# A change to a kernel

A Trainium2 kernel in raw Bass. Each change is traced through the code before it is run; then its result is given, and at the end why.

## The inputs

The reference program's inputs, by name, type and shape:

~~~text
L0_attn_x: float32 [2, 1024, 128]
L0_attn_Wq: float32 [128, 128]
L0_attn_Wk: float32 [128, 128]
L0_attn_Wv: float32 [128, 128]
L0_attn_Wo: float32 [128, 128]
L0_attn_lambda_q1: float32 [4]
L0_attn_lambda_k1: float32 [4]
L0_attn_lambda_q2: float32 [4]
L0_attn_lambda_k2: float32 [4]
L0_attn_subln_g: float32 [8]
L0_ffn_ln_w: float32 [128]
L0_ffn_Wg: float32 [128, 8]
L0_ffn_bg: float32 [8]
L0_ffn_W1a: float32 [8, 128, 512]
L0_ffn_b1a: float32 [8, 512]
L0_ffn_W1b: float32 [8, 128, 512]
L0_ffn_b1b: float32 [8, 512]
L0_ffn_W2: float32 [8, 512, 128]
L0_ffn_b2: float32 [8, 128]
L1_attn_attention_mask: int32 [4, 256]
L1_attn_ln_attn_g: float32 [128]
L1_attn_ln_attn_b: float32 [128]
L1_attn_Wq: float32 [128, 128]
L1_attn_bq: float32 [128]
L1_attn_Wk: float32 [128, 128]
L1_attn_bk: float32 [128]
L1_attn_Wv: float32 [128, 128]
L1_attn_bv: float32 [128]
L1_attn_ln_conv_g: float32 [128]
L1_attn_ln_conv_b: float32 [128]
L1_attn_conv_w: float32 [128, 32, 4]
L1_attn_conv_b: float32 [128]
L1_attn_ln_boom_g: float32 [128]
L1_attn_ln_boom_b: float32 [128]
L1_attn_Wb: float32 [512, 128]
L1_attn_bb: float32 [512]
L1_attn_Wu: float32 [128, 512]
L1_attn_bu: float32 [128]
L1_ffn_router_w: float32 [128, 16]
L1_ffn_router_b: float32 [16]
L1_ffn_w_gate: float32 [16, 128, 176]
L1_ffn_w_up: float32 [16, 128, 176]
L1_ffn_w_down: float32 [16, 176, 128]
L1_ffn_sw_gate: float32 [128, 176]
L1_ffn_sw_up: float32 [128, 176]
L1_ffn_sw_down: float32 [176, 128]
~~~

## The kernel

This version passes the check below. Parts that the changes do not touch are left out, as marked.

~~~python
import math
from contextlib import ExitStack
import concourse.bass as bass
from concourse import mybir
F32 = mybir.dt.float32
BF16 = mybir.dt.bfloat16
I32 = mybir.dt.int32
U32 = mybir.dt.uint32
ALU = mybir.AluOpType
ACT = mybir.ActivationFunctionType
AX = mybir.AxisListType.X
P = 128
NB, S = 2, 1024
N = NB * S
NT = N // P
QT = S // P
C = 512
NC = N // C
TPC = C // P
NH, HD = 16, 4
VD = 2 * HD + 1
NG = NB * 8
GB = 3
# ... lines 24 to 34 left out
CREDIT = 3
STEPS = 16
# ... lines 37 to 42 stand in the diff
CR = 3
CP = -(-CAP // CR)
CAPN = CP * CR
CAPS = CR * P
SLOTS = E1 * CAPS
RW = P + 2
EB = 4
R_B1A, R_B1B, R_BB, R_BQKV = 0, 4 * E0, 8 * E0, 8 * E0 + 4
R_GB = R_BQKV + 3
R_LNW, R_SUBLN = R_GB + 6, R_GB + 7
R_N = R_SUBLN + 1
# ... lines 54 to 57 left out
def program(nc, ctx, a, out):
    def sb(name, shape, dt=F32):
        return ctx.enter_context(nc.sbuf_tensor(name, shape, dt))
    def sem(name):
        return ctx.enter_context(nc.semaphore(name))
    ident = sb("ident", [P, P])
# ... lines 64 to 67 left out
    X = sb("X", [P, NT, P])
    XS = sb("XS", [P, NT, P])
    empty = XS[:].rearrange("p t d -> p (t d)")[:, 0:CR * RW]
    zeros = XS[:].rearrange("p t d -> p (t d)")[:, N - 2 * N // 4:N]
    XT = sb("XT", [P, N])
    TMP = sb("TMP", [P, N])
# ... lines 74 to 83 left out
    VC = sb("VC", [P, R_N])
# ... lines 85 to 89 left out
    cw = sb("cw", [P, 32, 4])
    w3 = sb("w3", [P, 3, P])
    wb = sb("wb", [P, 4, P])
    wu = sb("wu", [P, 4, P])
    rows = sb("rows", [P, 2, P])
    rw = sb("rw", [P, E1])
    rbb = sb("rbb", [P, E1])
    rev1 = sb("rev1", [P, E1])
# ... lines 98 to 103 stand in the diff
    swd = sb("swd", [FT, 2, P])
    with ExitStack() as first:
        def sa(name, shape, dt=F32):
            return first.enter_context(nc.sbuf_tensor(name, shape, dt))
# ... lines 108 to 126 left out
    L0 = sb("L0", [P, NT, E0])
    La = sb("La", [P, NT, E1])
    Lb = sb("Lb", [P, NT, E1])
# ... lines 130 to 148 stand in the diff
    wbt = sb("wbt", [P, 4, P])
# ... lines 150 to 165 stand in the diff
    XET = sb("XET", [P, 2, CR, CP])
    oid = sb("oid", [P, EB, CR], I32)
    slotw = sb("slotw", [P, EB, CR])
    HS = sb("HS", [FT, 2, C])
    H = sb("H", [FT, 2, 2, C])
    YE = KF[:, 0:EB * CR * P].rearrange("p (b r d) -> p b r d", b=EB, r=CR)
    YG = G[:].rearrange("p u f c -> p (u f c)").rearrange("p (t k d) -> p t k d", k=2, d=P)
    SM = [ctx.enter_context(nc.psum_tensor(f"SM{i}", [P, 2 * C], F32)) for i in range(2)]
    ST = [ctx.enter_context(nc.psum_tensor(f"ST{i}", [P, C], F32)) for i in range(3)]
    PV = ctx.enter_context(nc.psum_tensor("PVp", [P, C], F32))
    BK = [SM[0][:, 0:C], SM[0][:, C:2 * C], SM[1][:, 0:C], SM[1][:, C:2 * C],
          ST[0][:, :], ST[1][:, :], ST[2][:, :], PV[:, :]]
# ... lines 178 to 183 stand in the diff
        "in_w", "in_tab", "in_v", "in_ffn", "in_mix", "in_moe"))
    km_zeroed, pv_zeroed = sem("km_zeroed"), sem("pv_zeroed")
    const_set = sem("const_set")
    dve_step = sem("dve_step")
# ... lines 188 to 204 left out
    tok_ready = sem("tok_ready")
    tr_ready, tr_taken = sem("tr_ready"), sem("tr_taken")
    mo_ready, mo_taken = sem("mo_ready"), sem("mo_taken")
    fm_ready = sem("fm_ready")
# ... lines 209 to 218 stand in the diff
    lg_ready, prob_exp, prob_sub = sem("lg_ready"), sem("prob_exp"), sem("prob_sub")
    sel_ready, pos_ready = sem("sel_ready"), sem("pos_ready")
    idx_ready, scattered, zeroed = sem("idx_ready"), sem("scattered"), sem("zeroed")
# ... lines 222 to 224 left out
    xi_ready, rows_weighed = sem("xi_ready"), sem("rows_weighed")
    yg_loaded = [sem(f"yg_loaded{c}") for c in range(NC)]
# ... lines 227 to 231 left out
    result_ready, stored = sem("result_ready"), sem("stored")
# ... lines 233 to 243 left out
    def _(sp):
# ... lines 245 to 286 left out
        for r, n in ((R_BQKV, "bq"), (R_BQKV + 1, "bk"), (R_BQKV + 2, "bv"), (R_GB, "ln_conv_g"),
                     (R_GB + 1, "ln_conv_b"), (R_GB + 2, "ln_attn_g"), (R_GB + 3, "ln_attn_b"),
                     (R_GB + 4, "ln_boom_g"), (R_GB + 5, "ln_boom_b"), (R_LNW, "ln_w")):
            sp.dma_start(VR[r:r + 1, :], a[n].unsqueeze(0)).then_inc(in_v, 16)
# ... lines 291 to 294 left out
        sp.dma_start(bg0[:], a["bg"].partition_broadcast(P)).then_inc(in_ffn, 16)
        sp.dma_start(rev0[:], a["rev0"].partition_broadcast(P)).then_inc(in_ffn, 16)
        sp.dma_start(b2[:], a["b2"]).then_inc(in_ffn, 16)
        sp.dma_start(cw[:], a["conv_w"]).then_inc(in_mix, 16)
        for j, n in enumerate(("mWq", "mWk", "mWv")):
            sp.dma_start(w3[:, j, :], a[n]).then_inc(in_mix, 16)
        sp.dma_start(wb[:], a["Wb"].rearrange("(f p) d -> p f d", p=P)).then_inc(in_mix, 16)
        sp.dma_start(wu[:], a["Wu"].rearrange("d (f p) -> d f p", p=P)).then_inc(in_mix, 16)
        sp.dma_start(rows[:, 0, :], a["conv_b"].partition_broadcast(P)).then_inc(in_mix, 16)
# ... lines 304 to 309 stand in the diff
        sp.dma_start(swg[:, 0, :], a["sw_gate"]).then_inc(in_moe, 16)
        sp.dma_start(swg[:, 1, :], a["sw_up"]).then_inc(in_moe, 16)
        sp.dma_start(swd[:], a["sw_down"].rearrange("(f p) d -> p f d", p=FT)).then_inc(in_moe, 16)
        sp.dma_start(xslots.rearrange("(e p r) d -> p e (r d)", e=E1, p=P),
                     empty.unsqueeze(1).to_broadcast([P, E1, CR * RW])).then_inc(zeroed, 16)
# ... lines 315 to 317 left out
                load_group(u, i * GB + (GB + u))
        sp.wait_ge(pv_step, (NG - GB) * STEPS + CREDIT)
# ... lines 320 to 336 stand in the diff
            sp.dma_start(wd1[:, b, :, :],
                         a["w_down"][bass.ds(e, 1)].rearrange("e (f p) d -> p (e f) d", p=FT)).then_inc(w1_loaded[b], 16)
        def load_slots1(b, e):
            xr = xslots.rearrange("(e p r) d -> e p (r d)", e=E1, p=P)[bass.ds(e, 1), 0:CP]
            sp.dma_start(XE[0:CP, b, :, :].rearrange("p r d -> p (r d)"),
# ... lines 342 to 348 stand in the diff
            for b in range(EB):
                sp.wait_ge(h_done, i * (2 * EB) + (2 * NC + 2 * b + 4))
                load_slots1(b, i * EB + (EB + b))
                sp.wait_ge(ye_ready, i * EB + (b + 1))
# ... lines 353 to 362 stand in the diff
            sp.dma_start(ov[:, t:t + 4, :], XS[:, t:t + 4, :]).then_inc(stored, 16)
        sp.wait_ge(stored, 16 * NT // 4)
    @block.gpsimd
    def _(pool):
# ... lines 367 to 377 left out
        for j in range(2 * NC):
            c, w = divmod(j, 2)
            pool.wait_ge(part1_ready, j + 1)
            pool.tensor_tensor(parts[:, w, 2, C * c:C * (c + 1)], ra[:, j % 4, :], parts[:, w, 1, C * c:C * (c + 1)],
                               ALU.subtract).then_inc(parts_ready, 1)
# ... lines 383 to 386 left out
        flat = orows.rearrange("r d -> (r d)").rearrange("(p c) -> p c", p=P)
# ... lines 388 to 414 stand in the diff
                pool.sem_inc(rows_weighed, 1)
                for r in range(CR):
                    pool.indirect_dma_start(
                        orows[:, :], bass.IndirectOffsetOnAxis(ap=oid[0:CP, b, r:r + 1].bitcast(U32), axis=0),
                        YE[0:CP, b, r, :], None, bounds_check=2 * N - 1, oob_is_err=False).then_inc(y_scattered[b], 16)
    @block.tensor
    def _(pe):
# ... lines 422 to 470 left out
        def group(g, u, round_, last):
            v = (u + 1) % GB
            pos = 0
# ... lines 474 to 494 left out
            for s in range(STEPS):
# ... lines 496 to 501 left out
                if todo:
                    max_scores(v, k, pos, g)
                    k, pos, todo = k + 1, pos + 1, todo - 1
# ... lines 505 to 507 left out
                while todo:
                    max_scores(v, k, pos, g)
                    k, pos, todo = k + 1, pos + 1, todo - 1
# ... lines 511 to 551 left out
        for n, c in enumerate(SEQ_ORDER):
            turn(1, n, c, lambda t: XS[:, t, :], c)
# ... lines 554 to 606 stand in the diff
                t = TPC * c + k
# ... lines 608 to 663 left out
        def route1(c):
            pe.wait_ge(fm_ready, 5 * NC + c + 1)
            for k in range(TPC):
# ... lines 667 to 673 stand in the diff
                route1(c - 1)
# ... lines 675 to 687 left out
            ins.then_inc(shared_ready, 1)
# ... lines 689 to 697 stand in the diff
            if c:
                shared_down(c - 1)
        shared_down(NC - 1)
        def turn1(b, loads, e):
            pe.wait_ge(slots_loaded[b], loads)
# ... lines 703 to 706 left out
        def gate_up1(b, loads, e):
            pe.wait_ge(w1_loaded[b], loads)
# ... lines 709 to 739 left out
    def _(act):
        chain = Chain(act, act_step)
# ... lines 742 to 784 left out
        def turned(r, n, c, dst, scale=None, shift=None, bank0=0):
# ... lines 786 to 796 left out
        def deviation(c, second=None):
# ... lines 798 to 800 left out
            if second is not None:
                e, bias = second
                act.activation(std[:, 1, t], mv[:, t, 1], ACT.Sqrt, bias=bias, scale=1.0 + e)
            act.activation(std[:, 0, t], mv[:, t, 1], ACT.Sqrt, bias=eps5[:]).then_inc(std_ready, 1)
        def norm_stage(r, order, dst, scale=None, shift=None, bank0=0, second=None, after=None):
# ... lines 806 to 816 left out
        act.activation(rden[:, 0:NT * NH], ssq[:], ACT.Sqrt, bias=eps5[:],
                       scale=1.0 / (2 * HD)).then_inc(std_ready, 1)
        for n, c in enumerate(SEQ_ORDER):
            turned(0, n, c, xt)
# ... lines 821 to 841 stand in the diff
                   VC[:, R_GB + 0:R_GB + 1], VC[:, R_GB + 1:R_GB + 2], second=(EPS, eps55[:]))
        def take_qkv(c):
            for w in range(3):
                j = 3 * c + w
                act.wait_ge(qkv_ready, j + 1)
                act.activation((QF, KF, VF)[w][:, C * c:C * (c + 1)], BK[4 + j % 4], ACT.Identity,
                               bias=VC[:, R_BQKV + w:R_BQKV + w + 1]).then_inc(qkv_taken, 1)
        norm_stage(3, chunks, xt, VC[:, R_GB + 2:R_GB + 3], VC[:, R_GB + 3:R_GB + 4], after=take_qkv)
        norm_stage(4, chunks, xt, VC[:, R_GB + 4:R_GB + 5], VC[:, R_GB + 5:R_GB + 6], 4)
        for c in range(NC):
            if c >= 2:
                act.wait_ge(mo_ready, 4 * NC + c - 1)
            for f in range(4):
                j = 4 * c + f
                act.wait_ge(up_ready, j + 1)
                act.activation(G[:, c % 2, f, :], BK[j % 4], ACT.Gelu, bias=VC[:, R_BB + f:R_BB + f + 1]).then_inc(gelu_done, 1)
# ... lines 858 to 872 left out
        def weigh1(b, uses, e):
            act.wait_ge(ye_ready, e + 1)
            act.wait_ge(y_scattered[b], uses * (16 * CR) + 16)
            for r in range(CR):
                ins = act.activation(YE[0:CP, b, r, :], BK[4 + b % 2][0:CP, P * r:P * (r + 1)], ACT.Copy,
                                     scale=slotw[0:CP, b, r:r + 1])
# ... lines 879 to 891 left out
    def _(dve):
        chain = Chain(dve, dve_step)
        dve.memset(PV[:], 0.0).then_inc(pv_zeroed, 1)
        dve.wait_ge(in_w, 16 * 2)
        for w in range(2):
            scale = HD ** -0.5 if w == 0 else 1.0
            dve.tensor_scalar(wq2[:, 2 * w, :], wqkv[:, w, :], scale, None, ALU.mult)
            src = wqkv[:, w, :].rearrange("p (h t) -> p h t", t=2)
            dst = wq2[:, 2 * w + 1, :].rearrange("p (h t) -> p h t", t=2)
# ... lines 901 to 960 left out
        def group(g, u):
            v, k, pos = (u + 1) % GB, 0, 0
            for s in range(STEPS):
# ... lines 964 to 966 left out
                for _ in range(MAX_PER_STEP[s]):
                    take_max(v, k, pos, g)
                    k, pos = k + 1, pos + 1
# ... lines 970 to 1011 left out
        def norm(src, outs, order, prepare=None, double=False):
            def begin(c):
                if prepare is not None:
                    prepare(c)
                for t in tiles(c):
                    ins = dve.bn_stats(stats[:, t, :], src[:, t, :])
                chain(ins)
                for t in tiles(c):
                    ins = dve.bn_aggr(mv[:, t, :], stats[:, t, :])
                ins.then_inc(var_ready, 1)
            def finish(c):
                norms[0] += 1
                dve.wait_ge(std_ready, norms[0])
                ts = slice(TPC * c, TPC * (c + 1))
                w = 2 if double else 1
                chain(dve.reciprocal(rstd[:, 0:w, ts], std[:, 0:w, ts]))
                for dst, which, signal in outs:
                    for t in tiles(c):
                        ins = dve.tensor_scalar(dst[:, t, :], src[:, t, :], mv[:, t, 0:1], rstd[:, which, t:t + 1],
                                                ALU.subtract, ALU.mult)
                    if signal is None:
                        chain(ins)
                    else:
                        ins.then_inc(signal, 1)
            for n, c in enumerate(order):
                begin(c)
                if n:
                    finish(order[n - 1])
            finish(order[NC - 1])
# ... lines 1041 to 1045 left out
        def row(v_, n=NT):
            return v_.unsqueeze(1).to_broadcast([P, n, v_.shape[-1]])
        def each(v_, e):
            return v_.unsqueeze(2).to_broadcast([P, NT, e])
        def top2(L, rev, sa_, sb_, e):
            src = L
            for k in range(2):
# ... lines 1053 to 1057 left out
                if k == 0:
                    chain(dve.scalar_tensor_tensor(sb_, oh[:, 0, :, 0:e], -3.0e38, L, ALU.mult, ALU.add))
                    src = sb_
        dve.wait_ge(zeroed, 16)
        for b in range(EB):
# ... lines 1063 to 1072 stand in the diff
        chain(dve.tensor_tensor(top[:, 6, :], top[:, 7, :], top[:, 5, :], ALU.mult))
# ... lines 1074 to 1119 stand in the diff
            r = slice(S * b, S * (b + 1))
            dve.wait_ge(qkv_taken, 6 * (b + 1))
            chain(dve.tensor_tensor_scan(TMP[:, r], onesS[:], QF[:, r], 0.0, ALU.mult, ALU.add))
# ... lines 1123 to 1125 left out
            chain(dve.tensor_tensor(QF[:, r], QF[:, r], invp[:], ALU.mult))
            dve.tensor_tensor(QF[:, r], QF[:, r], VF[:, r], ALU.mult).then_inc(pool_done, 1)
        norm(X0, [(XS, 0, tok_ready)], range(NC), lambda c: add_chunk(X0, X0, 3 * NC + c, c, c))
# ... lines 1129 to 1135 stand in the diff
        dve.tensor_tensor(La[:], La[:], each(top[:, 0, :], E1), ALU.subtract).then_inc(prob_sub, 1)
        dve.wait_ge(prob_exp, 1)
        chain(dve.reduce_sum(top[:, 1, :], Lb[:], AX))
# ... lines 1139 to 1150 stand in the diff
        dve.tensor_tensor(XI[:, :, 0, P], top[:, 0, :], top[:, 5, :], ALU.mult)
        dve.tensor_tensor(XI[:, :, 1, P], top[:, 2, :], top[:, 5, :], ALU.mult)
        dve.tensor_copy(XI[:, :, :, P + 1], rowid[:])
        dve.sem_inc(h_done, 2)
        dve.wait_ge(pos_ready, 1)
        pos = BK[7][:, 0:E1 * NT].rearrange("p (e t) -> p t e", e=E1)
# ... lines 1157 to 1166 stand in the diff
            if c >= 2 and f == 0:
                dve.wait_ge(shared_ready, c - 1)
            dve.tensor_tensor(H[:, c % 2, f, :], HS[:, f, :], BK[2 * f + 1][0:FT, :], ALU.mult).then_inc(h_done, 1)
        def shared_out(c):
            dve.wait_ge(shared_ready, c + 1)
            dve.tensor_tensor(XS[:, TPC * c:TPC * (c + 1), :], BK[4 + c % 2].rearrange("p (k d) -> p k d", d=P),
                              XS[:, TPC * c:TPC * (c + 1), :], ALU.add).then_inc(shared_taken, 1)
        dve.sem_inc(shared_taken, 2)
# ... lines 1175 to 1184 left out
        def gate1(b, uses, e):
# ... lines 1186 to 1188 left out
            for f in range(2):
# ... lines 1190 to 1192 left out
                dve.tensor_tensor(H[:, b % 2, f, 0:CAPN], HS[:, f, 0:CAPN], BK[2 * f + 1][0:FT, 0:CAPN],
                                  ALU.mult).then_inc(h_done, 1)
# ... lines 1195 to 1201 left out
                gate1(b, i if u + 1 < EB else i + 1, e)
        for e in range(E1 - EB + 1, E1):
# ... lines 1204 to 1215 stand in the diff
    "subln_g": "L0_attn_subln_g", "ln_w": "L0_ffn_ln_w", "Wg": "L0_ffn_Wg", "bg": "L0_ffn_bg",
    "W1a": "L0_ffn_W1a", "b1a": "L0_ffn_b1a", "W1b": "L0_ffn_W1b", "b1b": "L0_ffn_b1b", "W2": "L0_ffn_W2",
# ... lines 1218 to 1226 left out
def _constants(np):
# ... lines 1228 to 1232 left out
    return {
# ... lines 1234 to 1236 left out
        "rev0": np.arange(E0, 0, -1).astype(f),
        "rev1": np.arange(E1, 0, -1).astype(f),
        "base1": (np.arange(E1) * CAPS).astype(f),
# ... lines 1240 to 1245 stand in the diff
def kernel(**inputs):
    import numpy as _np
# ... lines 1248 to 1260 left out
~~~

## The check

Each version is built for the chip and then run in the instruction-level simulator with its race detector on. The run must end, and the outputs must be finite and agree with the reference within bounds. A version can fail by a data race, a semaphore race, a deadlock, NaN or inf, wrong values, a read of memory that it has not written, or a refusal by the build. The simulator fills memory that was never written with NaN and refuses most reads of bytes that still belong to an earlier tile.

## Change 1, to the kernel above

~~~diff
--- before.py
+++ after.py
@@ -37,6 +37,9 @@
 MAX_PER_STEP = (3, 2, 2, 2, 3, 2, 2, 2, 3, 2, 2, 2, 3, 2, 0, 0)
 OUT_STEP = 2
 E0, F0 = 8, 512
+T0 = -(-((2 * N + E0 * (P - 1)) // P) // 4) * 4
+XB = 4
+PEEL = 3
 E1, F1 = 16, 176
 FT = F1 // 2
 CAP = 320
@@ -98,6 +101,7 @@
     base1 = sb("base1", [P, E1])
     seg = sb("seg", [P, E1 * NT])
     ltri = sb("ltri", [P, P])
+    steps0 = sb("steps0", [P, T0])
     rowid = sb("rowid", [P, NT, 2])
     ltrib = sb("ltrib", [P, P], BF16)
     swg = sb("swg", [P, 2, F1])
@@ -130,19 +134,23 @@
     oh = sb("oh", [P, 2, NT, E1])
     top = sb("top", [P, 8, NT])
     WE = sb("WE", [P, NT, E0])
-    WET = sb("WET", [E0, N])
-    WEc = sb("WEc", [P, 2, NT])
-    B1c = sb("B1c", [P, 2, 4])
-    w1a = sb("w1a", [P, 2, F0])
-    w1b = sb("w1b", [P, 2, F0])
-    w2 = sb("w2", [P, 2, 4, P])
-    gs = sb("gs", [P, 2, C])
-    G = sb("G", [P, 2, 4, C])
+    onesb = sb("onesb", [P, P], BF16)
+    selb = sb("selb", [P, E1, NT], BF16)
+    cumb = sb("cumb", [P, E1, NT], BF16)
+    totb = sb("totb", [P, E0], BF16)
+    self_ = sb("self_", [P, E1, NT])
+    cumf = sb("cumf", [P, E1, NT])
+    posx = sb("posx", [P, 2, NT, E1])
+    prod = sb("prod", [P, NT, E1])
+    idx = sb("idx", [P, NT, 2], I32)
+    fidx = sb("fidx", [P, 2, NT])
+    XI = sb("XI", [P, NT, 2, RW])
+    over = sb("over", [P, E0, NT])
+    ends = sb("ends", [P, 3, E0])
+    passed = sb("passed", [P, T0, E0])
+    tile_f = sb("tile_f", [P, T0])
+    tile_e = sb("tile_e", [P, T0], I32)
     HT = sb("HT", [P, NB, S + 3])
-    QF = sb("QF", [P, N])
-    KF = sb("KF", [P, N])
-    VF = sb("VF", [P, N])
-    X0 = sb("X0", [P, NT, P])
     cwm = sb("cwm", [P, 4, P])
     cwt = sb("cwt", [P, 4, P])
     w3t = sb("w3t", [P, 3, P])
@@ -150,16 +158,29 @@
     wut = sb("wut", [P, 4, P])
     invp = sb("invp", [P, S])
     onesS = sb("onesS", [P, S])
-    onesb = sb("onesb", [P, P], BF16)
-    selb = sb("selb", [P, E1, NT], BF16)
-    cumb = sb("cumb", [P, E1, NT], BF16)
-    self_ = sb("self_", [P, E1, NT])
-    cumf = sb("cumf", [P, E1, NT])
-    posx = sb("posx", [P, 2, NT, E1])
-    prod = sb("prod", [P, NT, E1])
-    idx = sb("idx", [P, NT, 2], I32)
-    fidx = sb("fidx", [P, 2, NT])
-    XI = sb("XI", [P, NT, 2, RW])
+    with ExitStack() as second:
+        def sc(name, shape, dt=F32):
+            return second.enter_context(nc.sbuf_tensor(name, shape, dt))
+        WET = TMP[0:E0, :]
+        W1A = sc("W1A", [P, E0, F0])
+        W1B = sc("W1B", [P, E0, F0])
+        W2 = sc("W2", [P, E0, 4, P])
+        B1 = sc("B1", [P, E0, 2, F0])
+        XE0 = sc("XE0", [P, XB, RW])
+        XT0 = sc("XT0", [P, 2, P])
+        A0 = sc("A0", [P, 2, F0])
+        U0 = sc("U0", [P, 2, F0])
+        SA0, G0 = A0, U0
+        GT0 = sc("GT0", [P, 2, 4, P])
+        YE0 = sc("YE0", [P, XB, P])
+        YG0 = W1A[:].rearrange("p e f -> p (e f)").rearrange("p (t k d) -> p t k d", k=2, d=P)
+        oid0 = sc("oid0", [P, XB], I32)
+        slotw0 = sc("slotw0", [P, XB])
+    QF = sb("QF", [P, N])
+    KF = sb("KF", [P, N])
+    VF = sb("VF", [P, N])
+    X0 = sb("X0", [P, NT, P])
+    G = sb("G", [P, 2, 4, C])
     wg1 = sb("wg1", [P, EB, 2, F1])
     wd1 = sb("wd1", [FT, EB, 2, P])
     XE = VF[:, 0:EB * CR * RW].rearrange("p (b r w) -> p b r w", b=EB, r=CR)
@@ -178,6 +199,8 @@
     qrows = nc.dram_tensor("qrows", [NBLK, NB * P, S], BF16, kind="Internal").ap()
     krows = nc.dram_tensor("krows", [NBLK, NB * P, S], BF16, kind="Internal").ap()
     xslots = nc.dram_tensor("xslots", [SLOTS, RW], F32, kind="Internal").ap()
+    xslots0 = nc.dram_tensor("xslots0", [T0 * P, RW], F32, kind="Internal").ap()
+    orows0 = nc.dram_tensor("orows0", [2 * N, P], F32, kind="Internal").ap()
     orows = nc.dram_tensor("orows", [2 * N, P], F32, kind="Internal").ap()
     in_id, in_x, in_wo = sem("in_id"), [sem(f"in_x{c}") for c in range(NC)], sem("in_wo")
     in_w, in_tab, in_v, in_ffn, in_mix, in_moe = (sem(n) for n in (
@@ -209,10 +232,16 @@
     r0_ready, r0_exp, we_ready = sem("r0_ready"), sem("r0_exp"), sem("we_ready")
     top_diff = sem("top_diff")
     wet_ready, wet_taken = sem("wet_ready"), sem("wet_taken")
-    w0_loaded = [sem(f"w0_loaded{u}") for u in range(2)]
-    wec_ready = sem("wec_ready")
-    ab_ready, silu_done, g_done = sem("ab_ready"), sem("silu_done"), sem("g_done")
-    y_ready, acc_done, e0_done = sem("y_ready"), sem("acc_done"), sem("e0_done")
+    w0_loaded = sem("w0_loaded")
+    sel0_ready, pos0_ready, tiles_ready = sem("sel0_ready"), sem("pos0_ready"), sem("tiles_ready")
+    s0_loaded = [sem(f"s0_loaded{b}") for b in range(XB)]
+    y0_scattered = [sem(f"y0_scattered{b}") for b in range(XB)]
+    yg0_loaded = [sem(f"yg0_loaded{c}") for c in range(NC)]
+    xe0_ready, xt0_taken, ab0_ready, sum0_ready, ab0_taken = (sem(n) for n in (
+        "xe0_ready", "xt0_taken", "ab0_ready", "sum0_ready", "ab0_taken"))
+    silu0_done, g0_done, gt0_ready, gt0_taken = (sem(n) for n in (
+        "silu0_done", "g0_done", "gt0_ready", "gt0_taken"))
+    y0_ready, y0_weighed, rows0_weighed = sem("y0_ready"), sem("y0_weighed"), sem("rows0_weighed")
     tw_ready, tw_taken = sem("tw_ready"), sem("tw_taken")
     cwm_ready = sem("cwm_ready")
     up_ready, gelu_done = sem("up_ready"), sem("gelu_done")
@@ -304,6 +333,7 @@
         sp.dma_start(rows[:, 1, :], a["bu"].partition_broadcast(P)).then_inc(in_mix, 16)
         sp.dma_start(rw[:], a["router_w"]).then_inc(in_moe, 16)
         sp.dma_start(rowid[:], a["rowid"]).then_inc(in_moe, 16)
+        sp.dma_start(steps0[:], a["steps0"].partition_broadcast(P)).then_inc(in_moe, 16)
         for dst, n in ((rbb[:], "router_b"), (rev1[:], "rev1"), (base1[:], "base1"), (seg[:], "seg")):
             sp.dma_start(dst, a[n].partition_broadcast(P)).then_inc(in_moe, 16)
         sp.dma_start(ltri[:], a["ltri"]).then_inc(in_moe, 16)
@@ -320,17 +350,31 @@
         load_group(0, NG - 1)
         sp.wait_ge(tok_ready, NC)
         sp.dma_start(invp[:], a["invp"].partition_broadcast(P)).then_inc(in_mix, 16)
-        def load_expert0(u, e):
-            sp.dma_start(w1a[:, u, :], a["W1a"][bass.ds(e, 1)].rearrange("e d f -> (e d) f")).then_inc(w0_loaded[u], 16)
-            sp.dma_start(w1b[:, u, :], a["W1b"][bass.ds(e, 1)].rearrange("e d f -> (e d) f")).then_inc(w0_loaded[u], 16)
-            sp.dma_start(w2[:, u, :, :],
-                         a["W2"][bass.ds(e, 1)].rearrange("e (f p) d -> p (e f) d", p=P)).then_inc(w0_loaded[u], 16)
-        for u in range(2):
-            load_expert0(u, u)
-        with sp.Fori(0, E0 // 2 - 1) as i:
-            for u in range(2):
-                sp.wait_ge(y_ready, 8 * i + (4 * u + 6))
-                load_expert0(u, 2 * i + (u + 2))
+        for e in range(E0):
+            sp.dma_start(W1A[:, e, :], a["W1a"][e]).then_inc(w0_loaded, 16)
+            sp.dma_start(W1B[:, e, :], a["W1b"][e]).then_inc(w0_loaded, 16)
+            sp.dma_start(B1[:, e, 0, :], a["b1a"][e].partition_broadcast(P)).then_inc(w0_loaded, 16)
+            sp.dma_start(B1[:, e, 1, :], a["b1b"][e].partition_broadcast(P)).then_inc(w0_loaded, 16)
+            sp.dma_start(W2[:, e, :, :], a["W2"][e].rearrange("(f p) d -> p f d", p=P)).then_inc(w0_loaded, 16)
+        def load_tile0(b, t):
+            sp.dma_start(XE0[:, b, :], xslots0.rearrange("(t p) w -> t p w", p=P)[bass.ds(t, 1)]
+                         .rearrange("t p w -> (t p) w")).then_inc(s0_loaded[b], 16)
+        sp.wait_ge(scattered, 16 * 2 * NT)
+        for b in range(XB):
+            load_tile0(b, b)
+        with sp.Fori(0, T0 // XB - 1) as i:
+            for b in range(XB):
+                sp.wait_ge(g0_done, i * XB + (b + 1))
+                load_tile0(b, i * XB + (XB + b))
+        def load_rows(dst, src, signal):
+            for c in range(NC):
+                sp.dma_start(dst[:, TPC * c:TPC * (c + 1), :, :].rearrange("p t k d -> p t (k d)"),
+                             src.rearrange("(t p k) d -> p t (k d)", p=P, k=2)[:, TPC * c:TPC * (c + 1), :])\
+                    .then_inc(signal[c], 16)
+        for b in range(XB):
+            sp.wait_ge(y0_scattered[b], 16 * (T0 // XB) + 16)
+        load_rows(YG0, orows0, yg0_loaded)
+        sp.wait_ge(tok_ready, 3 * NC)
         def load_weights1(b, e):
             sp.dma_start(wg1[:, b, 0, :], a["w_gate"][bass.ds(e, 1)].rearrange("e d f -> (e d) f")).then_inc(w1_loaded[b], 16)
             sp.dma_start(wg1[:, b, 1, :], a["w_up"][bass.ds(e, 1)].rearrange("e d f -> (e d) f")).then_inc(w1_loaded[b], 16)
@@ -342,7 +386,7 @@
                          xr.rearrange("e p c -> (e p) c")).then_inc(slots_loaded[b], 16)
         for b in range(EB):
             load_weights1(b, b)
-        sp.wait_ge(scattered, 16 * 2 * NT)
+        sp.wait_ge(scattered, 2 * 16 * 2 * NT)
         for b in range(EB):
             load_slots1(b, b)
         with sp.Fori(0, E1 // EB - 1) as i:
@@ -353,10 +397,7 @@
                 load_weights1(b, i * EB + (EB + b))
         for b in range(EB):
             sp.wait_ge(y_scattered[b], 16 * CR * (E1 // EB) + 16)
-        for c in range(NC):
-            sp.dma_start(YG[:, TPC * c:TPC * (c + 1), :, :].rearrange("p t k d -> p t (k d)"),
-                         orows.rearrange("(t p k) d -> p t (k d)", p=P, k=2)[:, TPC * c:TPC * (c + 1), :])\
-                .then_inc(yg_loaded[c], 16)
+        load_rows(YG, orows, yg_loaded)
         ov = out.rearrange("b (t p) d -> p (b t) d", p=P)
         for t in range(0, NT, 4):
             sp.wait_ge(result_ready, t // 4 + 1)
@@ -388,27 +429,35 @@
         for b in range(EB):
             w = 2 * N // EB
             pool.dma_start(flat[:, w * b:w * (b + 1)], zeros).then_inc(y_scattered[b], 16)
+        n = T0 // XB
+        for b in range(XB):
+            pool.dma_start(xslots0.rearrange("(t p) w -> p t w", p=P)[:, n * b:n * (b + 1), :],
+                           empty[:, 0:RW].unsqueeze(1).to_broadcast([P, n, RW])).then_inc(y0_scattered[b], 16)
         with pool.Fori(0, (NG - 1 - GB) // GB) as i:
             for u in range(GB):
                 pool.wait_ge(pv_step, (i * GB + u) * STEPS + (STEPS + CREDIT))
                 pool.tensor_copy(VG[u][:], V[:, :, bass.ds(2 * (i * GB + (GB + u)), 2), :]).then_inc(vg_ready, 1)
         pool.wait_ge(pv_step, (NG - GB) * STEPS + CREDIT)
         pool.tensor_copy(VG[0][:], V[:, :, 2 * (NG - 1):2 * NG, :]).then_inc(vg_ready, 1)
-        pool.wait_ge(we_ready, 1)
-        with pool.Fori(0, E0 // 2) as i:
-            for u in range(2):
-                pool.wait_ge(acc_done, i * 8 + (4 * u + 1))
-                pool.tensor_copy(B1c[:, u, :], VC[:, bass.ds(8 * i + (R_B1A + 4 * u), 4)])
-                pool.tensor_copy(WEc[:, u, :].unsqueeze(2),
-                                 WE[:, :, bass.ds(2 * i + u, 1)]).then_inc(wec_ready, 1)
-        pool.wait_ge(zeroed, 16)
-        pool.wait_ge(xi_ready, 1)
-        pool.wait_ge(idx_ready, 1)
-        for t in range(NT):
-            for k in range(2):
+        def scatter_pairs(dst, n, slots, emptied):
+            for s in emptied:
+                pool.wait_ge(s, 16)
+            pool.wait_ge(xi_ready, n)
+            pool.wait_ge(idx_ready, n)
+            for t in range(NT):
+                for k in range(2):
+                    pool.indirect_dma_start(
+                        dst[:, :], bass.IndirectOffsetOnAxis(ap=idx[:, t, k:k + 1].bitcast(U32), axis=0),
+                        XI[:, t, k, :], None, bounds_check=slots - 1, oob_is_err=False).then_inc(scattered, 16)
+        scatter_pairs(xslots0, 1, T0 * P, y0_scattered)
+        with pool.Fori(0, T0 // XB) as i:
+            for b in range(XB):
+                pool.wait_ge(y0_weighed, i * XB + (b + 1))
+                pool.sem_inc(rows0_weighed, 1)
                 pool.indirect_dma_start(
-                    xslots[:, :], bass.IndirectOffsetOnAxis(ap=idx[:, t, k:k + 1].bitcast(U32), axis=0),
-                    XI[:, t, k, :], None, bounds_check=SLOTS - 1, oob_is_err=False).then_inc(scattered, 16)
+                    orows0[:, :], bass.IndirectOffsetOnAxis(ap=oid0[:, b:b + 1].bitcast(U32), axis=0),
+                    YE0[:, b, :], None, bounds_check=2 * N - 1, oob_is_err=False).then_inc(y0_scattered[b], 16)
+        scatter_pairs(xslots, 2, SLOTS, [zeroed])
         with pool.Fori(0, E1 // EB) as i:
             for b in range(EB):
                 pool.wait_ge(ye_taken, i * EB + (b + 3))
@@ -554,53 +603,87 @@
             if n:
                 route0(n - 1)
         route0(NC - 1)
+        def positions(e):
+            pe.matmul(BK[7][:, 0:e * NT], ltrib[:], selb[:, 0:e, :].rearrange("p e t -> p (e t)"), start=True, stop=False)
+            return pe.matmul(BK[7][:, 0:e * NT], onesb[:], cumb[:, 0:e, :].rearrange("p e t -> p (e t)"),
+                             start=False, stop=True)
+        pe.wait_ge(sel0_ready, 1)
+        positions(E0)
+        pe.matmul(BK[7][:, E0 * NT:E0 * (NT + 1)], onesb[:], totb[:], start=True, stop=True).then_inc(pos0_ready, 1)
         pe.wait_ge(we_ready, 1)
         for c in range(NC):
             for k in range(TPC):
                 ins = pe.transpose(BK[c][0:E0, P * k:P * (k + 1)], WE[:, TPC * c + k, :], ident[:])
             ins.then_inc(wet_ready, 1)
+        pe.wait_ge(idx_ready, 1)
         for c in range(NC):
             pe.wait_ge(wet_taken, c + 1)
             for k in range(TPC):
                 t = TPC * c + k
                 ins = pe.matmul(BK[4 + c][:, P * k:P * (k + 1)], WET[:, P * t:P * (t + 1)], b2[:], start=True, stop=True)
             ins.then_inc(mo_ready, 1)
-        pe.wait_ge(mo_taken, 2 * NC)
-        pe.sem_inc(y_ready, 2)
-        with pe.Fori(0, E0 // 2) as i:
-            def up0(u, c, f):
-                j = 16 * u + 4 * c + f
-                pe.wait_ge(g_done, i * 32 + (j + 1))
-                for y, w in ((0, w1a), (1, w1b)):
-                    ins = pe.matmul(BK[2 * (j % 2) + y], w[:, u, P * f:P * (f + 1)], XT[:, C * c:C * (c + 1)],
-                                    start=True, stop=True)
-                ins.then_inc(ab_ready, 1)
-            def down0(n):
-                u = n // 4
-                pe.wait_ge(g_done, i * 32 + (4 * n + 6))
-                pe.wait_ge(acc_done, i * 8 + (n + 4))
-                for k in range(TPC):
-                    for f in range(4):
-                        ins = pe.matmul(BK[4 + n % 2][:, P * k:P * (k + 1)], G[:, n % 2, f, P * k:P * (k + 1)],
-                                        w2[:, u, f, :], start=(f == 0), stop=(f == 3))
-                ins.then_inc(y_ready, 1)
-            for u in range(2):
-                pe.wait_ge(w0_loaded[u], 48 * i + 48)
-                for c in range(NC):
-                    for f in range(4):
-                        up0(u, c, f)
-                        if f == 1 and (u or c):
-                            down0(4 * u + c - 1)
-            down0(7)
         pe.wait_ge(in_mix, 16 * 9)
         pe.wait_ge(cwm_ready, 1)
-        for bank, src, n in ((4, cwm, 4), (5, w3, 3), (6, wb, 4), (7, wu, 4)):
-            if bank < 6:
-                pe.wait_ge(acc_done, 32 + 5)
+        for bank, src, n in ((0, cwm, 4), (1, w3, 3), (2, wb, 4), (3, wu, 4)):
             for j in range(n):
                 ins = pe.transpose(BK[bank][:, P * j:P * (j + 1)], src[:, j, :], ident[:])
             ins.then_inc(tw_ready, 1)
+        def turn_x0(b, loads, t):
+            pe.wait_ge(s0_loaded[b], loads * 16)
+            pe.wait_ge(xt0_taken, t)
+            pe.transpose(BK[6][:, 0:P], XE0[:, b, 0:P], ident[:]).then_inc(xe0_ready, 1)
+        def up0(h, t, free):
+            e = pe.value_load(tile_e[0:1, bass.ds(t, 1)], min_val=0, max_val=E0 - 1)
+            pe.wait_ge(xt0_taken, t + 1)
+            if free is not None:
+                pe.wait_ge(ab0_taken, free)
+            for y, w in ((0, W1A), (1, W1B)):
+                ins = pe.matmul(BK[2 * h + y], XT0[:, h, :], w[:, bass.ds(e, 1), :].rearrange("p e f -> p (e f)"),
+                                start=True, stop=True)
+            ins.then_inc(ab0_ready, 1)
+        def turn_g0(h, t, free):
+            pe.wait_ge(g0_done, t + 1)
+            if free is not None:
+                pe.wait_ge(gt0_taken, free)
+            for f in range(4):
+                ins = pe.transpose(BK[4][:, P * f:P * (f + 1)], G0[:, h, P * f:P * (f + 1)], ident[:])
+            ins.then_inc(gt0_ready, 1)
+        def down0(h, t, free):
+            e = pe.value_load(tile_e[0:1, bass.ds(t, 1)], min_val=0, max_val=E0 - 1)
+            pe.wait_ge(gt0_taken, t + 1)
+            if free is not None:
+                pe.wait_ge(y0_weighed, free)
+            for f in range(4):
+                ins = pe.matmul(BK[7][:, 0:P], GT0[:, h, f, :], W2[:, bass.ds(e, 1), f, :].rearrange("p e d -> p (e d)"),
+                                start=(f == 0), stop=(f == 3))
+            ins.then_inc(y0_ready, 1)
+        pe.wait_ge(mo_taken, 2 * NC)
         pe.wait_ge(tw_taken, 4)
+        pe.wait_ge(tiles_ready, 1)
+        pe.wait_ge(w0_loaded, 16 * 5 * E0)
+        pe.wait_ge(s0_loaded[0], 16)
+        pe.transpose(BK[6][:, 0:P], XE0[:, 0, 0:P], ident[:]).then_inc(xe0_ready, 1)
+        for t in range(PEEL):
+            turn_x0(t + 1, 1, t + 1)
+            up0(t % 2, t, t - 1 if t >= 2 else None)
+            if t >= 1:
+                turn_g0((t - 1) % 2, t - 1, t - 1 if t >= 2 else None)
+            if t >= 2:
+                down0(t % 2, t - 2, None)
+        with pe.Fori(0, (T0 - 4) // 4) as i:
+            for u in range(4):
+                t, h = i * 4 + (PEEL + u), (PEEL + u) % 2
+                turn_x0(u, i + 2, i * 4 + (PEEL + u + 1))
+                up0(h, t, i * 4 + (PEEL + u - 1))
+                turn_g0(1 - h, i * 4 + (PEEL + u - 1), i * 4 + (PEEL + u - 1))
+                down0(h, i * 4 + (PEEL + u - 2), i * 4 + (PEEL + u - 2))
+        t = T0 - 1
+        up0(t % 2, t, t - 1)
+        turn_g0((t - 1) % 2, t - 1, t - 1)
+        down0(t % 2, t - 2, t - 2)
+        turn_g0(t % 2, t, t)
+        down0((t - 1) % 2, t - 1, t - 1)
+        down0(t % 2, t, t)
         def conv(c):
             pe.wait_ge(fm_ready, 2 * NC + c + 1)
             for k in range(TPC):
@@ -667,7 +750,7 @@
                 t = TPC * c + k
                 ins = pe.matmul(BK[4][:, E1 * t:E1 * (t + 1)], XT[:, P * t:P * (t + 1)], rw[:], start=True, stop=True)
             ins.then_inc(lg_ready, 1)
-        pe.wait_ge(in_moe, 16 * 10)
+        pe.wait_ge(in_moe, 16 * 11)
         for c in range(NC):
             turn(5, c, c, lambda t: X[:, t, :], c)
             if c:
@@ -689,9 +772,7 @@
         def j_parity(j):
             return j % 2
         pe.wait_ge(sel_ready, 1)
-        pe.matmul(BK[7][:, 0:E1 * NT], ltrib[:], selb[:].rearrange("p e t -> p (e t)"), start=True, stop=False)
-        pe.matmul(BK[7][:, 0:E1 * NT], onesb[:], cumb[:].rearrange("p e t -> p (e t)"),
-                  start=False, stop=True).then_inc(pos_ready, 1)
+        positions(E1).then_inc(pos_ready, 1)
         for c in range(NC):
             for f in range(2):
                 up1(2 * c + f, XT[:, C * c:C * (c + 1)], C, lambda y, f=f: swg[:, y, FT * f:FT * (f + 1)])
@@ -821,21 +902,50 @@
         norm_stage(1, SEQ_ORDER, xt, VC[:, R_LNW:R_LNW + 1], second=(EPS_FFN, epsf[:]))
         act.wait_ge(top_diff, 1)
         act.activation(top[:, 5, :], top[:, 4, :], ACT.Exp).then_inc(r0_exp, 1)
+        for k in range(2):
+            ins = act.copy(XI[:, :, k, 0:P], XS[:])
+        ins.then_inc(xi_ready, 1)
         for c in range(NC):
             act.wait_ge(wet_ready, c + 1)
             act.copy(WET[:, C * c:C * (c + 1)], BK[c][0:E0, :]).then_inc(wet_taken, 1)
-        with act.Fori(0, E0 // 2) as i:
-            for u in range(2):
-                act.wait_ge(wec_ready, 2 * i + (u + 1))
-                for c in range(NC):
-                    for f in range(4):
-                        j = 16 * u + 4 * c + f
-                        act.wait_ge(ab_ready, i * 32 + (j + 1))
-                        act.activation(gs[:, j % 2, :], BK[2 * (j % 2)], ACT.Silu,
-                                       bias=B1c[:, u, f:f + 1]).then_inc(silu_done, 1)
         act.wait_ge(tw_ready, 4)
-        for bank, dst, n in ((4, cwt, 4), (5, w3t, 3), (6, wbt, 4), (7, wut, 4)):
+        for bank, dst, n in ((0, cwt, 4), (1, w3t, 3), (2, wbt, 4), (3, wut, 4)):
             act.copy(dst[:].rearrange("p j d -> p (j d)"), BK[bank][:, 0:P * n]).then_inc(tw_taken, 1)
+        def take_x0(h, t):
+            act.wait_ge(xe0_ready, t + 1)
+            act.activation(XT0[:, h, :], BK[6][:, 0:P], ACT.Copy, scale=VC[:, R_LNW:R_LNW + 1]).then_inc(xt0_taken, 1)
+        def silu0(h, t):
+            act.wait_ge(sum0_ready, t + 1)
+            act.activation(SA0[:, h, :], A0[:, h, :], ACT.Silu).then_inc(silu0_done, 1)
+        def take_g0(h, t):
+            act.wait_ge(gt0_ready, t + 1)
+            act.copy(GT0[:, h, :, :].rearrange("p f t -> p (f t)"), BK[4]).then_inc(gt0_taken, 1)
+        def weigh0(b, uses, t):
+            act.wait_ge(y0_ready, t + 1)
+            act.wait_ge(y0_scattered[b], uses * 16 + 16)
+            act.activation(YE0[:, b, :], BK[7][:, 0:P], ACT.Copy, scale=slotw0[:, b:b + 1]).then_inc(y0_weighed, 1)
+        take_x0(0, 0)
+        for t in range(PEEL):
+            take_x0((t + 1) % 2, t + 1)
+            silu0(t % 2, t)
+            if t >= 1:
+                take_g0((t - 1) % 2, t - 1)
+            if t >= 2:
+                weigh0(t - 2, 0, t - 2)
+        with act.Fori(0, (T0 - 4) // 4) as i:
+            for u in range(4):
+                h, b = (PEEL + u) % 2, (PEEL + u - 2) % XB
+                take_x0(1 - h, i * 4 + (PEEL + u + 1))
+                silu0(h, i * 4 + (PEEL + u))
+                take_g0(1 - h, i * 4 + (PEEL + u - 1))
+                weigh0(b, i if PEEL + u - 2 < XB else i + 1, i * 4 + (PEEL + u - 2))
+        t = T0 - 1
+        silu0(t % 2, t)
+        take_g0((t - 1) % 2, t - 1)
+        weigh0((t - 2) % XB, (t - 2) // XB, t - 2)
+        take_g0(t % 2, t)
+        weigh0((t - 1) % XB, (t - 1) // XB, t - 1)
+        weigh0(t % XB, t // XB, t)
         act.wait_ge(in_mix, 16 * 9)
         chunks = range(NC)
         norm_stage(2, chunks, lambda c: HT[:, c // 2, 3 + C * (c % 2):3 + C * (c % 2 + 1)],
@@ -1063,10 +1173,29 @@
             dve.wait_ge(y_scattered[b], 16)
         norm(X, [(XS, 1, tok_ready), (X, 0, None)], SEQ_ORDER,
              lambda c: add_chunk(X, X, SEQ_ORDER.index(c), c, 4 + c), True)
+        dve.memset(HT[:, :, 0:3], 0.0)
+        dve.memset(onesS[:], 1.0)
+        dve.memset(onesb[:], 1.0)
+        dve.wait_ge(in_moe, 16 * 11)
+        dve.tensor_copy(ltrib[:], ltri[:])
+        chain(dve.memset(cwm[:], 0.0))
+        dve.wait_ge(in_mix, 16 * 9)
+        for q in range(4):
+            r = slice(32 * q, 32 * (q + 1))
+            ins = dve.tensor_copy(cwm[r, :, r], cw[r, :, :].rearrange("p i t -> p t i"))
+        ins.then_inc(cwm_ready, 1)
+        def select(e):
+            chain(dve.tensor_tensor(self_[:, 0:e, :].rearrange("p e t -> p t e"), oh[:, 0, :, 0:e], oh[:, 1, :, 0:e], ALU.add))
+            chain(dve.tensor_tensor_scan(cumf[:, 0:e, :].rearrange("p e t -> p (e t)"), seg[:, 0:e * NT],
+                                         self_[:, 0:e, :].rearrange("p e t -> p (e t)"), 0.0, ALU.mult, ALU.add))
+            dve.tensor_copy(selb[:, 0:e, :], self_[:, 0:e, :])
+            return dve.tensor_tensor(cumb[:, 0:e, :], cumf[:, 0:e, :], self_[:, 0:e, :], ALU.subtract)
         dve.wait_ge(r0_ready, NC)
         chain(dve.tensor_tensor(L0[:], BK[4][:, 0:NT * E0].rearrange("p (t e) -> p t e", e=E0), row(bg0[:]), ALU.add))
         top2(L0[:], rev0[:], La[:, :, 0:E0], Lb[:, :, 0:E0], E0)
         dve.tensor_tensor(top[:, 4, :], top[:, 2, :], top[:, 0, :], ALU.subtract).then_inc(top_diff, 1)
+        select(E0)
+        dve.tensor_copy(totb[:], cumf[:, 0:E0, NT - 1]).then_inc(sel0_ready, 1)
         dve.wait_ge(r0_exp, 1)
         chain(dve.tensor_scalar(top[:, 6, :], top[:, 5, :], 1.0, None, ALU.add))
         chain(dve.reciprocal(top[:, 7, :], top[:, 6, :]))
@@ -1074,46 +1203,63 @@
         dve.tensor_tensor(La[:, :, 0:E0], oh[:, 0, :, 0:E0], each(top[:, 7, :], E0), ALU.mult)
         chain(dve.tensor_tensor(Lb[:, :, 0:E0], oh[:, 1, :, 0:E0], each(top[:, 6, :], E0), ALU.mult))
         dve.tensor_tensor(WE[:], La[:, :, 0:E0], Lb[:, :, 0:E0], ALU.add).then_inc(we_ready, 1)
+        dve.tensor_copy(XI[:, :, 0, P], top[:, 7, :])
+        dve.tensor_copy(XI[:, :, 1, P], top[:, 6, :])
+        dve.tensor_copy(XI[:, :, :, P + 1], rowid[:])
+        def pair_slots(e):
+            for k in range(2):
+                chain(dve.tensor_tensor(prod[:, :, 0:e], posx[:, 0, :, 0:e], oh[:, k, :, 0:e], ALU.mult))
+                chain(dve.reduce_sum(fidx[:, k, :], prod[:, :, 0:e], AX))
+            dve.tensor_copy(idx[:].rearrange("p t k -> p k t"), fidx[:]).then_inc(idx_ready, 1)
+        dve.wait_ge(pos0_ready, 1)
+        pos = BK[7][:, 0:E0 * NT].rearrange("p (e t) -> p t e", e=E0)
+        total = BK[7][:, E0 * NT:E0 * (NT + 1)]
+        chain(dve.tensor_tensor(over[:], total.unsqueeze(2).to_broadcast([P, E0, NT]),
+                                steps0[:, 0:NT].unsqueeze(1).to_broadcast([P, E0, NT]), ALU.is_gt))
+        chain(dve.reduce_sum(ends[:, 0, :], over[:], AX))
+        chain(dve.tensor_scalar(ends[:, 0, :], ends[:, 0, :], float(P), None, ALU.mult))
+        chain(dve.tensor_tensor_scan(ends[:, 1, :], onesS[:, 0:E0], ends[:, 0, :], 0.0, ALU.mult, ALU.add))
+        chain(dve.tensor_tensor(ends[:, 2, :], ends[:, 1, :], ends[:, 0, :], ALU.subtract))
+        chain(dve.tensor_tensor(posx[:, 0, :, 0:E0], pos, row(ends[:, 2, :]), ALU.add))
+        pair_slots(E0)
+        chain(dve.tensor_tensor(passed[:], steps0[:].unsqueeze(2).to_broadcast([P, T0, E0]),
+                                ends[:, 1, :].unsqueeze(1).to_broadcast([P, T0, E0]), ALU.is_ge))
+        chain(dve.reduce_sum(tile_f[:], passed[:], AX))
+        dve.tensor_scalar(tile_e[:], tile_f[:], float(E0 - 1), None, ALU.min).then_inc(tiles_ready, 1)
         for c in range(NC):
             add_chunk(X, X, NC + c, c, 4 + c)
-        dve.sem_inc(g_done, 2)
-        dve.sem_inc(acc_done, 5)
-        with dve.Fori(0, E0 // 2) as i:
-            def gate0(u, c, f):
-                j = 16 * u + 4 * c + f
-                dve.wait_ge(silu_done, i * 32 + (j + 1))
-                if f == 0:
-                    dve.wait_ge(y_ready, i * 8 + (4 * u + c + 1))
-                dve.scalar_tensor_tensor(G[:, c % 2, f, :], BK[2 * (j % 2) + 1], VC[:, bass.ds(8 * i + (R_B1B + 4 * u + f), 1)],
-                                         gs[:, j % 2, :], ALU.add, ALU.mult).then_inc(g_done, 1)
-            def sum0(n):
-                u, c = divmod(n, 4)
-                dve.wait_ge(y_ready, i * 8 + (n + 3))
-                dve.wait_ge(acc_done, i * 8 + (n + 2))
-                dve.wait_ge(wec_ready, 2 * i + (u + 1))
-                for k in range(TPC):
-                    t = TPC * c + k
-                    ins = dve.scalar_tensor_tensor(X[:, t, :], BK[4 + n % 2][:, P * k:P * (k + 1)],
-                                                   WEc[:, u, t:t + 1], X[:, t, :], ALU.mult, ALU.add)
-                ins.then_inc(acc_done, 1)
-            for u in range(2):
-                for c in range(NC):
-                    for f in range(4):
-                        gate0(u, c, f)
-                    if u or c:
-                        sum0(4 * u + c - 1)
-            sum0(7)
-        dve.wait_ge(acc_done, 32 + 5)
-        dve.memset(HT[:, :, 0:3], 0.0)
-        dve.memset(onesS[:], 1.0)
-        dve.memset(onesb[:], 1.0)
-        chain(dve.memset(cwm[:], 0.0))
-        dve.wait_ge(in_mix, 16 * 9)
-        for q in range(4):
-            r = slice(32 * q, 32 * (q + 1))
-            ins = dve.tensor_copy(cwm[r, :, r], cw[r, :, :].rearrange("p i t -> p t i"))
-        ins.then_inc(cwm_ready, 1)
-        norm(X, [(XS, 1, tok_ready), (X, 0, None)], range(NC), None, True)
+        def gate0(h, b, uses, t, free):
+            e = dve.value_load(tile_e[0:1, bass.ds(t, 1)], min_val=0, max_val=E0 - 1)
+            dve.wait_ge(ab0_ready, t + 1)
+            dve.tensor_tensor(A0[:, h, :], BK[2 * h], B1[:, bass.ds(e, 1), 0, :].rearrange("p e f -> p (e f)"),
+                              ALU.add).then_inc(sum0_ready, 1)
+            if free is not None:
+                dve.wait_ge(gt0_ready, free)
+            dve.tensor_tensor(U0[:, h, :], BK[2 * h + 1], B1[:, bass.ds(e, 1), 1, :].rearrange("p e f -> p (e f)"),
+                              ALU.add).then_inc(ab0_taken, 1)
+            dve.wait_ge(y0_scattered[b], uses * 16 + 16)
+            dve.tensor_copy(oid0[:, b:b + 1], XE0[:, b, P + 1:P + 2])
+            dve.tensor_copy(slotw0[:, b:b + 1], XE0[:, b, P:P + 1])
+            dve.wait_ge(silu0_done, t + 1)
+            dve.tensor_tensor(G0[:, h, :], SA0[:, h, :], U0[:, h, :], ALU.mult).then_inc(g0_done, 1)
+        dve.wait_ge(tiles_ready, 1)
+        dve.wait_ge(w0_loaded, 16 * 5 * E0)
+        for t in range(PEEL):
+            gate0(t % 2, t, 0, t, t - 1 if t >= 2 else None)
+        with dve.Fori(0, (T0 - 4) // 4) as i:
+            for u in range(4):
+                gate0((PEEL + u) % 2, (PEEL + u) % XB, i if PEEL + u < XB else i + 1, i * 4 + (PEEL + u),
+                      i * 4 + (PEEL + u - 1))
+        t = T0 - 1
+        gate0(t % 2, t % XB, t // XB, t, t - 1)
+        def add_rows(dst, rows2, signal):
+            def add(c):
+                dve.wait_ge(signal[c], 16)
+                t = slice(TPC * c, TPC * (c + 1))
+                for k in range(2):
+                    chain(dve.tensor_tensor(dst[:, t, :], rows2[:, t, k, :], dst[:, t, :], ALU.add))
+            return add
+        norm(X, [(XS, 1, tok_ready), (X, 0, None)], range(NC), add_rows(X, YG0, yg0_loaded), True)
         chain(dve.tensor_tensor(X0[:], X[:], row(rows[:, 0, :]), ALU.add))
         norm(X0, [(XS, 0, tok_ready)], range(NC), lambda c: add_chunk(X0, X0, 2 * NC + c, c, 4 + c))
         for b in range(NB):
@@ -1129,7 +1275,7 @@
         chain(dve.tensor_tensor(X[:], X[:], X0[:], ALU.add))
         chain(dve.tensor_tensor(X[:], X[:], row(rows[:, 1, :]), ALU.add))
         norm(X, [(X, 0, tok_ready)], range(NC), lambda c: add_chunk(X, X, 4 * NC + c, c, 4 + c))
-        dve.wait_ge(in_moe, 16 * 10)
+        dve.wait_ge(in_moe, 16 * 11)
         dve.wait_ge(lg_ready, NC)
         chain(dve.tensor_tensor(La[:], BK[4][:, 0:NT * E1].rearrange("p (t e) -> p t e", e=E1), row(rbb[:]), ALU.add))
         chain(dve.tensor_reduce(top[:, 0, :], La[:], AX, ALU.max))
@@ -1139,12 +1285,7 @@
         chain(dve.reciprocal(top[:, 2, :], top[:, 1, :]))
         chain(dve.tensor_tensor(La[:], Lb[:], each(top[:, 2, :], E1), ALU.mult))
         top2(La[:], rev1[:], prod[:], Lb[:], E1)
-        chain(dve.tensor_tensor(self_[:].rearrange("p e t -> p t e"), oh[:, 0], oh[:, 1], ALU.add))
-        chain(dve.tensor_tensor_scan(cumf[:].rearrange("p e t -> p (e t)"), seg[:],
-                                     self_[:].rearrange("p e t -> p (e t)"), 0.0, ALU.mult, ALU.add))
-        dve.tensor_copy(selb[:], self_[:])
-        dve.tensor_copy(ltrib[:], ltri[:])
-        dve.tensor_tensor(cumb[:], cumf[:], self_[:], ALU.subtract).then_inc(sel_ready, 1)
+        select(E1).then_inc(sel_ready, 1)
         chain(dve.tensor_tensor(top[:, 4, :], top[:, 0, :], top[:, 2, :], ALU.add))
         chain(dve.tensor_scalar(top[:, 4, :], top[:, 4, :], 1e-9, None, ALU.add))
         chain(dve.reciprocal(top[:, 5, :], top[:, 4, :]))
@@ -1157,10 +1298,7 @@
         dve.tensor_scalar(posx[:, 1], pos, float(CAP), None, ALU.is_ge)
         chain(dve.tensor_tensor(posx[:, 0], pos, row(base1[:]), ALU.add))
         chain(dve.scalar_tensor_tensor(posx[:, 0], posx[:, 1], float(FAR), posx[:, 0], ALU.mult, ALU.add))
-        for k in range(2):
-            chain(dve.tensor_tensor(prod[:], posx[:, 0], oh[:, k], ALU.mult))
-            chain(dve.reduce_sum(fidx[:, k, :], prod[:], AX))
-        dve.tensor_copy(idx[:].rearrange("p t k -> p k t"), fidx[:]).then_inc(idx_ready, 1)
+        pair_slots(E1)
         def gate_shared(c, f):
             j = 2 * c + f
             dve.wait_ge(h_silu, j + 1)
@@ -1204,12 +1342,7 @@
             if e + 1 < E1:
                 take_tokens1((e + 1) % EB, e + 1)
             gate1(e % EB, e // EB, e)
-        def add_rows(c):
-            dve.wait_ge(yg_loaded[c], 16)
-            t = slice(TPC * c, TPC * (c + 1))
-            for k in range(2):
-                chain(dve.tensor_tensor(XS[:, t, :], YG[:, t, k, :], XS[:, t, :], ALU.add))
-        norm(XS, [(XS, 0, result_ready)], range(NC), add_rows)
+        norm(XS, [(XS, 0, result_ready)], range(NC), add_rows(XS, YG, yg_loaded))
 _NAMES = {
     "x": "L0_attn_x", "Wq": "L0_attn_Wq", "Wk": "L0_attn_Wk", "Wv": "L0_attn_Wv", "Wo": "L0_attn_Wo",
     "lq1": "L0_attn_lambda_q1", "lk1": "L0_attn_lambda_k1", "lq2": "L0_attn_lambda_q2", "lk2": "L0_attn_lambda_k2",
@@ -1240,6 +1373,7 @@
         "rowid": (2 * (np.arange(P)[:, None, None] + P * np.arange(NT)[None, :, None])
                   + np.arange(2)[None, None, :]).astype(f),
         "seg": np.tile((np.arange(NT) > 0).astype(f), E1),
+        "steps0": (P * np.arange(T0)).astype(f),
         "ltri": np.triu(np.ones((P, P), f), 1),
         "invp": f(1.0) / np.arange(1, S + 1, dtype=f),
     }
~~~

### Trace

1. Hunks in order.
- Constants: T0, XB=4, PEEL=3. New `steps0`.
- Buffers: WET, w1a, gs and their kin go; routing buffers move up. A `second` stack holds W1A, W1B, W2, B1, XE0, XT0, A0, U0, GT0, YE0, then QF, KF, VF, X0, G follow it. WET becomes `TMP[0:E0, :]`.
- DRAM `xslots0`, `orows0`; new semaphores s0_loaded, y0_scattered, yg0_loaded and the 0-pipeline ones.
- SP: one more in_moe load, all experts loaded once, tile loads, `load_rows`, a wait on `tok_ready` 3*NC, `scattered` doubled.
- Pool: four new DMAs filling xslots0 from `empty[:, 0:RW]`, `scatter_pairs`, scatter of YE0 rows.
- PE: `positions` in BK[7], weight transposes in banks 0 to 3, the tile pipeline in banks 0 to 4, 6, 7.
- ACT: XI copies, `take_x0`, `silu0`, `take_g0`, `weigh0`.
- DVE: memsets and casts moved up, `select`, `pair_slots`, `gate0`, `add_rows`.
- Constants table: `steps0`.

2. Trip counts. 2N + 8*127 = 4096 + 1016 = 5112; 5112 // 128 = 39; rounded up to a multiple of 4 gives T0 = 40. The sum of ceil(n_e/128) is at most 39, so the pairs fit. `over` compares n_e with 0, 128, ..., 1920, which yields ceil(n_e/128) for n_e up to 2048. The peel covers t = 0..2, Fori(0, 9) with u = 0..3 covers 3..38, and the tail is 39. All 40 tiles are visited once.

3. in_moe count: rw, rowid, steps0, four broadcasts, ltri, two swg, swd make 11; PE and DVE wait 16 * 11. Agrees. w0_loaded: 5 DMAs for each of 8 experts, 16 * 40 = 640, and both PE and DVE wait `16 * 5 * E0` = 640. Agrees.

4. Tile loads. `load_tile0(b, b)` gives each s0_loaded[b] 16. In the loop slot b is reloaded after g0_done = 4i + b + 1, that is after tile 4i + b is gated. Does anything still read XE0[b] then? PE transposed it before ab0_ready, and DVE copied oid0 and slotw0 earlier on its own queue than the signalling multiply. In the PE loop u = 0, i = 0 turns tile 4 from slot 0 at loads i + 2 = 2, matching. At i = 8, u = 3 it turns tile 39, slot 3, loads 10, matching 1 + 9.

5. Pipeline hazards, middle trip t = 7. up0 waits ab0_taken 6, so tile 5 has left banks 2, 3. turn_g0(6) waits gt0_taken 6, so bank 4 is free of tile 5. down0(5) waits y0_weighed 5, so BK[7] is free of tile 4. In gate0, A0[h] is rewritten after ab0_ready t+1, which PE raises in up0(t), behind its g0_done wait in turn_g0(t-2) for the multiply that read A0[h]; U0[h] is rewritten after gt0_ready = t-1, so the transpose of t-2 is over. The XT0 half h is overwritten by take_x0(t+1) only after xe0_ready t+2; PE issues that transpose after up0(t-1) in program order, and the Trainium skill's TensorE page says matmuls complete in program order. These close.

6. y0_scattered values. The fill gives each b 16; ten scatters per b follow. weigh0 and gate0 ask for uses * 16 + 16; for t = 39, b = 3, uses = 9, value 160, which is the fill plus nine scatters. SP asks 16 * 10 + 16 = 176. Each scatter on b is issued after y0_weighed for that tile, which itself needed the previous scatter's count, so no two increments on b overlap. Sound. The fill is ahead of the pair scatter too: `scatter_pairs(xslots0, 1, T0 * P, y0_scattered)` waits 16 on every member.

7. Overlay. wg1 and KF, VF now lie over `second`. SP waits `tok_ready` 3*NC before load_weights1; the last increment of the third tok_ready group follows the reads of YG0 on DVE. W1A reused as YG0 is read in only after every y0_scattered reaches 176, which follows the last matmul. These close on printed lines. The full space total cannot be formed because lines 64 to 67, 74 to 83 and 85 to 89 are left out.

8. The source of the new fill. `empty = XS[:].rearrange("p t d -> p (t d)")[:, 0:CR * RW]`, that is XS columns 0 to 389. The new DMA reads `empty[:, 0:RW]`, columns 0 to 129: XS tile 0 and the first two columns of tile 1. Its only signal is `y0_scattered[b]`, four DMAs of ten tiles each. Who next writes these bytes? `norm(X, [(XS, 1, tok_ready), (X, 0, None)], SEQ_ORDER, ...)` on DVE: its `finish(0)` writes `dst[:, t, :]` for t = 0..3.

9. Is that write held behind the reads? In front of the norm stand `dve.wait_ge(zeroed, 16)`, which covers SP's fill of xslots from `empty`, and `dve.wait_ge(y_scattered[b], 16)` for each b, which covers Pool's copies of `zeros`. No printed line there waits for y0_scattered, and unchanged lines cannot name that semaphore, since this change creates it. Its waits are: Pool in scatter_pairs, after xi_ready and so after this norm; gate0 on DVE, later in program order; weigh0; SP's final wait. All follow the XS write.

10. Can an indirect order close it? The four y0 DMAs are issued on Pool after the y_scattered ones, so completion of the latter says nothing of the former. Pool then goes on to the VG copies without waiting for them; vg_ready shows that the DMAs were issued, not that they read. The DMA page of the Trainium skill says the completion semaphore is the only ordering a kernel author has. The attention phase is long, so the data may well land in time, yet nothing orders the read against the write. The suspicion stands: a write-after-read on XS between the Pool-queued DMA and DVE.

11. Remaining places, briefly. WET in TMP is written by ACT after wet_ready, and PE's b2 products follow wet_taken. BK[7] is read for positions by DVE before idx_ready, and PE waits idx_ready before writing BK[7] for c = 3. Banks 0 to 3 are taken by wet_taken before the weight transposes. XI columns 0..127 come from ACT and 128, 129 from DVE, with xi_ready and idx_ready both awaited. No further fault found here.

12. Weighing. Counts, tile pipeline and overlays hold. The unguarded reuse of XS meets the detector at the round-one norm, ahead of everything in the new expert phase, and is unordered on every schedule. A space refusal stays possible but unshown. The forecast is a data race on XS.

Verdict before the run: it fails with a data race (chance of passing: 8 in 100).

### Result

The version failed with a data race.

~~~text
RaceCondition: Single-core race (core 0)
WRITE(XS) without proper synchronization with prior op READ(XS) that updates y0_scattered3 to 16, but this WRITE only waited on y0_scattered3 >= 0. The prior op is SDMA packets on SWDGE queue 0 (qPoolDynamic) engines 0,1,2,3,4,5,6,7,8,9,10,11,12,13,14,15 (#7 on engine 0).
Prior Instruction I-557 :  PL DMACopy out=[dt.float32@xslots0_set+499200:[[130, 128], [16640, 10], [1, 130]]] in=[dt.float32@XS_set:[[2048, 128], [0, 10], [1, 130]]] queue=qPoolDynamic mode=Copy oob_is_err=True cce_op=AluOpType.bypass single_packet=False ant_dge_precooked=False  update:S[y0_scattered3]+=16
Current Instruction I-6665 : DVE TensorScalarPtr wait:S[dve_step]>=20 out=[dt.float32@XS_set:[[2048, 128], [1, 128]]] in=[dt.float32@X_set:[[2048, 128], [1, 128]], dt.float32@mv_set:[[32, 128], [1, 1]], dt.float32@rstd_set+16:[[32, 128], [1, 1]]] op0=AluOpType.subtract reverse0=False op1=AluOpType.mult reverse1=False apply_transpose=False is_tensor_scalar_addr=False is_scalar_tensor_tensor=False is_tensor_tensor_scan=False negate_second_output=False 
~~~

## Trying a fix

Steps 8 to 10 found this. The prior read is the fourth fill: offset 499200 is 30 * 16640, so b = 3, signalling `y0_scattered3`. The late write is XS tile 0 in the round-one norm. DVE must wait for all four fills. `gate0` has a kindred gap: U0 is read back without a wait.

~~~diff
--- before.py
+++ after.py
@@ -1172,4 +1172,6 @@
         for b in range(EB):
             dve.wait_ge(y_scattered[b], 16)
+        for b in range(XB):
+            dve.wait_ge(y0_scattered[b], 16)
         norm(X, [(XS, 1, tok_ready), (X, 0, None)], SEQ_ORDER,
              lambda c: add_chunk(X, X, SEQ_ORDER.index(c), c, 4 + c), True)
@@ -1242,4 +1244,5 @@
             dve.tensor_copy(slotw0[:, b:b + 1], XE0[:, b, P:P + 1])
             dve.wait_ge(silu0_done, t + 1)
+            dve.wait_ge(ab0_taken, t + 1)
             dve.tensor_tensor(G0[:, h, :], SA0[:, h, :], U0[:, h, :], ALU.mult).then_inc(g0_done, 1)
         dve.wait_ge(tiles_ready, 1)
~~~

Each fill's full count now precedes DVE's first XS write, and the later scatters on these semaphores follow that wait, so no count is mixed. Pool issues the fills before any work that needs this norm, so no cycle arises. `ab0_taken` reaches t + 1 with tile t's U0 add, already issued ahead of the new wait. No space is added. The remaining risk is a fault in the expert phase or left-out lines that the early stop hid. Chance of passing: 77 in 100.

The patched version passed the check.

The pass confirms that the fills' completion counts close the race. The patch cures the fault; the patched version was not run on a chip. The norm may no longer start beside a fill, an overlap given up; the change stays whole. The `ab0_taken` wait was never tested alone, so its need is unproven. "DVE's first XS write" rests on left-out lines, where `empty`, an XS view, must be written before the fills read it, by an engine that is not shown. The printed code supports only this norm's first XS write.

## Why change 1 failed

The Trainium skill's DMA page gives the rule: a transfer's full completion count orders it. Before the change, the waits on `zeroed` and `y_scattered` covered the printed DMAs that read XS as a filler.

On a chip the order is equally absent, and a late read would fill `xslots0` with normalised tokens. The attention phase in between makes this unlikely; whether it would occur is not run.

The trace in hindsight. Steps 8 to 10 decided it. One detail of step 9 is false: in `scatter_pairs` Pool waits on `y0_scattered` before `xi_ready`, not after it, so that wait need not follow the XS write. It holds back Pool and not DVE's norm, so the conclusion stands. The recounts hold, among them 40 tiles, 11 loads, 640, 160 and 176. One omission: step 5 follows U0 only up to its rewriting. In `gate0` the multiply reads `U0` after DVE's own add, and `silu0_done` covers only `A0`. The patched version adds `dve.wait_ge(ab0_taken, t + 1)` there; whether the checker objects without it is not run, and two copies stand between, where the VectorE page found one intervening op enough in the cases it measured. Step 7 rests on left-out lines for the numbering of the `tok_ready` groups. The result settles the doubt over space: the build succeeded.

To carry over. When a change adds a DMA that reads a buffer, find the next writer of those bytes and check that something orders it after that DMA's reads. For an engine's write the DMA's full completion count does this, awaited by the writer or by an engine whose later signal the writer awaits. Waits for older readers alone, issued before the new one, do not cover it.
